# A change to a kernel

A Trainium2 kernel in raw Bass. Each change is traced through the code before it is run; then its result is given, and at the end why.

## The inputs

From the reference program:

~~~python
kernel_name = 'mk_xattn_ffn_d2_seqx_r4_5eabf1'
~~~

The reference program's inputs, by name, type and shape:

~~~text
x: float32 [16, 256, 256]
ctx_1024: float32 [16, 256, 256]
mask_1x1xSxS2_if1: int32 [1, 1, 256, 256]
L0_xattn_Wq: float32 [256, 256]
L0_xattn_bq: float32 [256]
L0_xattn_Wk: float32 [256, 256]
L0_xattn_bk: float32 [256]
L0_xattn_Wv: float32 [256, 256]
L0_xattn_bv: float32 [256]
L0_xattn_Wo: float32 [256, 256]
L0_xattn_bo: float32 [256]
L0_ffn_router_w: float32 [256, 16]
L0_ffn_router_b: float32 [16]
L0_ffn_gate_up_proj: float32 [16, 256, 512]
L0_ffn_gate_up_bias: float32 [16, 512]
L0_ffn_down_proj: float32 [16, 256, 256]
L0_ffn_down_bias: float32 [16, 256]
L1_xattn_Wq: float32 [256, 256]
L1_xattn_bq: float32 [256]
L1_xattn_Wk: float32 [256, 256]
L1_xattn_bk: float32 [256]
L1_xattn_Wv: float32 [256, 256]
L1_xattn_bv: float32 [256]
L1_xattn_Wo: float32 [256, 256]
L1_xattn_bo: float32 [256]
L1_ffn_w_gate: int32 [768, 256]
L1_ffn_w_up: int32 [768, 256]
L1_ffn_w_down: int32 [256, 768]
~~~

## The kernel

This version passes the check below. Parts that the changes do not touch are left out, as marked.

~~~python
from contextlib import ExitStack
import numpy as np
import concourse.bass as bass
from concourse import mybir
ALU = mybir.AluOpType
ACT = mybir.ActivationFunctionType
F32 = mybir.dt.float32
F32R = mybir.dt.float32r
F16 = mybir.dt.float16
BF16 = mybir.dt.bfloat16
I32 = mybir.dt.int32
U32 = mybir.dt.uint32
AX_X = mybir.AxisListType.X
P = 128
D = 256
KC = D // P
TOKENS = 4096
H = 16
E = 16
DH = D // H
UNIT = 256
UNITS = TOKENS // UNIT
QT = UNIT // P
EPS = 1e-5
MSTEP = 32768.0
# ... lines 26 to 31 stand in the diff
        @block.gpsimd
# ... lines 33 to 43 stand in the diff
        ps_s = ctx.enter_context(nc.psum_tensor(f"{tag}_ps_s", [P, 2, QT, UNIT], F32))
        ps_t = ctx.enter_context(nc.psum_tensor(f"{tag}_ps_t", [P, 2, QT, UNIT], F32))
        ps_o = ctx.enter_context(nc.psum_tensor(f"{tag}_ps_o", [P, 2, 2, UNIT], F32))
        ps_a = ctx.enter_context(nc.psum_tensor(f"{tag}_ps_a", [P, 2, UNIT], F32))
        ps_b = ctx.enter_context(nc.psum_tensor(f"{tag}_ps_b", [P, 2, UNIT], F32))
        w_raw = sb("w_raw", [P, 4, D])
        wq = sb("wq", [P, 2, KC, D], F32R)
        wk = sb("wk", [P, 2, KC, D], F32R)
        wv = sb("wv", [P, 2, KC, D], F32R)
        wo = sb("wo", [P, 2, 4, D], F32R)
        bq = sb("bq", [P, 2])
        bk = sb("bk", [P, 2])
        bv = sb("bv", [P, D])
# ... lines 57 to 64 stand in the diff
        cin = sb("cin", [P, 2, KC, UNIT])
        chi = sb("chi", [P, 2, KC, UNIT], F32R)
        clo = sb("clo", [P, 2, KC, UNIT], F32R)
        qs = sb("qs", [P, 2, 8, UNIT], F16)
        ks = sb("ks", [P, 2, 8, UNIT], F16)
        v1 = sb("v1", [P, 2, QT, H, 32])
        stats = sb("stats", [P, QT, 6])
        mv = sb("mv", [P, QT, 2])
        rstd = sb("rstd", [P, QT])
        xn = sb("xn", [P, QT, D])
        xhi = sb("xhi", [P, KC, UNIT], F32R)
        xlo = sb("xlo", [P, KC, UNIT], F32R)
# ... lines 77 to 85 stand in the diff
        yout = sb("yout", [P, 2, QT, D])
        w_loaded = sem("w_loaded")
# ... lines 88 to 93 stand in the diff
            @block.sync
            def _(sp):
                sp.dma_start(bq[:], w["bq"]).then_inc(const_loaded, 16)
# ... lines 97 to 104 stand in the diff
                    sp.dma_start(w_raw[:, 0:4 if name == "wo" else 2, :], w[name]).then_inc(w_loaded, 16)
            @block.gpsimd
            def _(pool):
                nc.gpsimd.memset(ident[:], 0.0).then_inc(gp, 1)
                nc.gpsimd.memset(ident16[:], 0.0).then_inc(gp, 1)
                nc.gpsimd.memset(v1[:], 1.0).then_inc(gp, 1)
                nc.gpsimd.memset(half[:], -0.5).then_inc(gp, 1)
                pool.wait_ge(gp, 4)
                for m in (ident, ident16):
                    nc.gpsimd.affine_select(out=m[:], in_=m[:], compare_op=ALU.not_equal, fill=1.0, base=0,
                                            pattern=[[-1, P]], channel_multiplier=1).then_inc(gp, 1)
# ... lines 116 to 122 stand in the diff
                    dve.wait_ge(w_loaded, 16 * (n + 1))
                    if name == "wq":
                        nc.vector.tensor_scalar(w_raw[:, 0:c], w_raw[:, 0:c], DH ** -0.5, None, ALU.mult).then_inc(const_ready, 1)
                        done += 1
                        dve.wait_ge(const_ready, done)
                    nc.vector.tensor_copy(dst[:, 0], w_raw[:, 0:c]).then_inc(const_ready, 1)
# ... lines 129 to 137 stand in the diff
        xn_done = sem("xn_done"); xt_done = sem("xt_done"); xhi_done = sem("xhi_done"); xlo_done = sem("xlo_done")
        chi_done = sem("chi_done"); clo_done = sem("clo_done"); xbo_done = sem("xbo_done")
        q_done = sem("q_done"); k_done = sem("k_done"); v_done = sem("v_done")
        qh_done = sem("qh_done"); ql_done = sem("ql_done"); kh_done = sem("kh_done"); kl_done = sem("kl_done")
        v1_done = sem("v1_done"); qs_stacked = sem("qs_stacked"); ks_stacked = sem("ks_stacked")
        s_done = sem("s_done"); max_done = sem("max_done"); mtr_done = sem("mtr_done"); mh_done = sem("mh_done")
# ... lines 144 to 156 stand in the diff
            step(-2, 0, False, False, True)
            step(-1, 1, False, True, True)
            with eng.Fori(0, UNITS // 2 - 1) as r:
# ... lines 160 to 163 left out
        def start(eng, sems):
            for s in sems:
                eng.sem_inc(s, CREDIT)
        with nc.Block() as block:
            @block.sync
            def _(sp):
                def load(u, b):
                    sp.wait_ge(xn_done, c1 + 2 * (u - 1))
                    sp.wait_ge(xbo_done, c1 + u - 1)
                    for q, view in enumerate(x_in(u)):
                        sp.dma_start(xin[:, b, q], view).then_inc(x_loaded[b], 16)
                    sp.wait_ge(clo_done, c1 + u - 1)
                    sp.sem_inc(apart, 1)
                    sp.dma_start(cin[:, b], ctx_t(u)).then_inc(ctx_loaded[b], 16)
                def step(u, b, t, s, p):
                    if not s and not t:
                        load(0, 0)
                        load(1, 1)
                    if s:
# ... lines 183 to 189 stand in the diff
                            sp.wait_ge(st_done, c1 + 16 * u + 16)
                            sp.sem_inc(apart, 1)
                        for dst, stacked, hi, lo, hi_done, lo_done, order in (
                                (qs, qs_stacked, 0, 1, qh_done, ql_done, (0, 2, 1)),
                                (ks, ks_stacked, 2, 3, kh_done, kl_done, (0, 1, 2))):
                            parts = (hi, lo, hi) if dst is qs else (hi, hi, lo)
                            sp.wait_ge(hi_done, c1 + u + 3)
                            for n in order:
                                if parts[n] == lo:
                                    sp.wait_ge(lo_done, c1 + u + 3)
                                for par in range(2):
                                    row = 64 * par + 16 * n
# ... lines 202 to 221 left out
                for b in range(2):
                    sp.wait_ge(stored[b], 16 + 32 * (UNITS // 2))
            @block.gpsimd
# ... lines 225 to 231 stand in the diff
                    pool.wait_ge(xn_done, c1 + 2 * n)
                    pool.sem_inc(apart, 1)
# ... lines 234 to 245 stand in the diff
                        last = nc.gpsimd.tensor_tensor(xbo[:, b, q], xin[:, b, q], bo[:], ALU.add)
                    last.then_inc(xbo_done, 1)
                run_units(pool, step)
            @block.scalar
            def _(act):
                start(act, counters["act"])
# ... lines 252 to 370 stand in the diff
                                                           bv[:].rearrange("p (h d) -> p h d", d=DH), ALU.add)
                        last.then_inc(v1_done, 1)
                    if t:
                        dve.wait_ge(wo_done, c1 + u + 1)
                        dve.wait_ge(xbo_done, c1 + u + 1)
# ... lines 376 to 380 left out
                        nc.vector.tensor_tensor(yout[:, b], ps_b[:], xbo[:, b], ALU.add).then_inc(y_done, 1)
                run_units(dve, step)
            @block.tensor
            def _(pe):
                start(pe, counters["pe"])
                def three(out, pairs):
                    ops = [(x, y) for ah, al, bh, bl in pairs for x, y in ((ah, bh), (ah, bl), (al, bh))]
                    for i, (x, y) in enumerate(ops):
                        last = nc.tensor.matmul(out, x, y, start=i == 0, stop=i == len(ops) - 1)
# ... lines 390 to 459 stand in the diff
                        last.then_inc(v_done, 1)
# ... lines 461 to 472 stand in the diff
def routed_experts(nc, x_in, x_out, w):
    T = TOKENS // P
    C = 4
    CH = T // C
    K = 4
    R = SLOT_ROWS
# ... lines 479 to 482 left out
    with ExitStack() as ctx:
        def sb(name, shape, dt=F32):
            return ctx.enter_context(nc.sbuf_tensor(f"ex_{name}", shape, dt))
        def sem(name):
            return ctx.enter_context(nc.semaphore(f"ex_{name}"))
# ... lines 488 to 495 left out
        ident = sb("ident", [P, P]); ident16 = sb("ident16", [P, P], F16)
        apart = sem("apart")
        with ExitStack() as rctx:
            def rt(name, shape, dt=F32):
                return rctx.enter_context(nc.sbuf_tensor(f"rt_{name}", shape, dt))
            def rsem(name):
                return rctx.enter_context(nc.semaphore(f"rt_{name}"))
# ... lines 503 to 505 left out
            ps_t = rctx.enter_context(nc.psum_tensor("rt_ps_t", [P, 512], F32))
# ... lines 507 to 512 left out
            xin = rt("xin", [P, 2, C, D]); xn = rt("xn", [P, 2, C, D]); xh = rt("xh", [P, 2, C, 2, D], F16)
# ... lines 514 to 520 left out
            stats_done = rsem("stats_done"); mv_done = rsem("mv_done"); var_done = rsem("var_done"); rstd_done = rsem("rstd_done")
            xn_done = rsem("xn_done"); hi_done = rsem("hi_done"); lo_done = rsem("lo_done")
            xt_done = rsem("xt_done"); xt_copied = rsem("xt_copied"); lg_done = rsem("lg_done"); lg_added = rsem("lg_added")
# ... lines 524 to 530 left out
            with nc.Block() as block:
# ... lines 532 to 652 left out
                def _(pe):
# ... lines 654 to 667 left out
                    for s in (xt_done, lg_done):
                        pe.sem_inc(s, CREDIT)
                    chunks(pe, step)
            ex = rt("ex", [P, T, K]); total = rt("total", [P, T])
# ... lines 672 to 678 stand in the diff
            step_done = rsem("step_done"); ex_done = rsem("ex_done"); took_done = rsem("took_done"); rank_done = rsem("rank_done")
            lanes_done = rsem("lanes_done"); groups_done = rsem("groups_done"); added = rsem("added"); inverted = rsem("inverted")
            with nc.Block() as block:
                @block.vector
                def _(dve):
                    n = 0
                    def then(ins):
                        nonlocal n
                        n += 1
                        ins.then_inc(step_done, 1)
                        dve.wait_ge(step_done, n)
                    nc.vector.tensor_tensor(ex[:], best[:, :, 0:K], best[:, :, 0:1].to_broadcast([P, T, K]), ALU.subtract).then_inc(ex_done, 1)
# ... lines 691 to 707 left out
                    then(nc.vector.reduce_sum(tiles[:], over[:], axis=AX_X))
                    then(nc.vector.tensor_tensor_scan(end[:], one_e[:], tiles[:], 0.0, ALU.mult, ALU.add))
                    then(nc.vector.tensor_tensor(first[:], end[:], tiles[:], ALU.subtract))
                    then(nc.vector.tensor_scalar(first[:], first[:], float(R), None, ALU.mult))
                    then(nc.vector.tensor_tensor(rank[:], upto[:].rearrange("p e t -> p t e"), sums[:], ALU.subtract))
                    then(nc.vector.tensor_tensor(rank[:], rank[:], ps_r[:, 1].rearrange("p (t e) -> p t e", e=E), ALU.add))
                    then(nc.vector.tensor_tensor(rank[:], rank[:], first[:].unsqueeze(1).to_broadcast([P, T, E]), ALU.add))
# ... lines 715 to 728 stand in the diff
                            dve.wait_ge(added, t - 3)
                        nc.vector.tensor_tensor(at_lane[:, s], lanef[:, t].unsqueeze(2).to_broadcast([P, K, P]),
                                                row_iota[:].unsqueeze(1).to_broadcast([P, K, P]), ALU.is_equal).then_inc(lanes_done, 1)
                        for k in range(K):
                            nc.vector.tensor_scalar(at_group[:, s, k], half_iota[:], groupf[:, t, k:k + 1], token_id[:, t:t + 1],
                                                    ALU.is_equal, ALU.mult).then_inc(groups_done, 1)
                    then(nc.vector.tensor_tensor(past[:], end[0:1].unsqueeze(1).to_broadcast([1, TILES, E]),
# ... lines 736 to 759 left out
        with ExitStack() as cctx:
            def cb(name, shape, dt=F32):
                return cctx.enter_context(nc.sbuf_tensor(f"cp_{name}", shape, dt))
            def csem(name):
                return cctx.enter_context(nc.semaphore(f"cp_{name}"))
# ... lines 765 to 768 left out
            rows = cb("rows", [P, 2, 2, 2 * D], F16)
# ... lines 770 to 776 left out
            y_done = csem("y_done"); y_copied = csem("y_copied")
# ... lines 778 to 790 left out
            def at(i, each=1):
# ... lines 792 to 903 left out
        with ExitStack() as mctx:
            def mb(name, shape, dt=F32):
                return mctx.enter_context(nc.sbuf_tensor(f"cb_{name}", shape, dt))
            def msem(name):
                return mctx.enter_context(nc.semaphore(f"cb_{name}"))
            ps_s = mctx.enter_context(nc.psum_tensor("cb_ps_s", [P, 2, 512], F32))
# ... lines 910 to 998 left out
def gated_ffn(nc, x_in, x_out, w):
    U = 512
    UN = TOKENS // U
    QT = U // P
    HC = 768 // P
    S = float(np.float32(1.0 / 127.0))
    with ExitStack() as ctx:
        def sb(name, shape, dt=F32):
            return ctx.enter_context(nc.sbuf_tensor(f"ff_{name}", shape, dt))
        def sem(name):
            return ctx.enter_context(nc.semaphore(f"ff_{name}"))
# ... lines 1010 to 1017 left out
        ident = sb("ident", [P, P]); half = sb("half", [P, QT])
        xin = sb("xin", [P, 2, QT, D])
        xres = sb("xres", [P, 2, QT, D])
        stats = sb("stats", [P, QT, 6]); mv = sb("mv", [P, QT, 2]); rstd = sb("rstd", [P, QT])
        xn = sb("xn", [P, QT, D])
        xhi = sb("xhi", [P, KC, U], F32R); xlo = sb("xlo", [P, KC, U], F32R)
# ... lines 1024 to 1061 left out
        c1 = CREDIT
        x_loaded = [sem("x_loaded0"), sem("x_loaded1")]
        res_loaded = [sem("res_loaded0"), sem("res_loaded1")]
        stats_done = sem("stats_done"); mv_done = sem("mv_done"); rs1 = sem("rs1"); rstd_done = sem("rstd_done")
        xn_done = sem("xn_done"); xt_done = sem("xt_done"); xhi_done = sem("xhi_done"); xlo_done = sem("xlo_done")
# ... lines 1067 to 1086 left out
        with nc.Block() as block:
# ... lines 1088 to 1200 left out
            def _(pe):
                start(pe, counters["pe"])
                def step(u, b, n, g, d):
                    for j in range(HC):
# ... lines 1205 to 1214 left out
                        if d and j < 4:
# ... lines 1216 to 1218 left out
                            toks = slice(j * P, j * P + P)
# ... lines 1220 to 1232 left out
def build(nc, ins, out, only=None):
    x = ins["x"]
    scratch = lambda name: nc.dram_tensor(name, [TOKENS, D], F32, kind="Internal").ap()
    x1 = out if only == "L0" else scratch("x1")
    x2 = out if only == "MOE" else scratch("x2")
    x3 = out if only == "L1" else scratch("x3")
    def natural(a):
        return lambda u: [a[bass.ds(u * UNIT + q * P, P), :] for q in range(2)]
    def wide(a):
        return lambda u: a[bass.ds(u * 512, 512), :].rearrange("(q p) d -> p q d", p=P)
    def by_position(a):
        v = a.rearrange("(b n) d -> n b d", b=16)
        return lambda u: [v[bass.ds(u * 16 + 8 * q, 8)] for q in range(2)]
    def weights(layer):
        w = {n: ins[f"{layer}_{n}"] for n in ("wq", "wk", "wv", "wo", "bq", "bk", "bv", "bo")}
        for n in ("wq", "wk", "wv", "wo"):
            w[n] = w[n].rearrange("(c p) n -> p c n", p=P)
        return w
    def tiles(a):
        return a.rearrange("(q p) k -> p q k", p=P)
# ... lines 1253 to 1263 stand in the diff
def layout(i):
    a = {"x": i["x"].reshape(TOKENS, D)}
    ctx = i["ctx_1024"]
    a["ctxT0"] = ctx.transpose(2, 0, 1).reshape(D, TOKENS)
# ... lines 1268 to 1275 stand in the diff
            a[f"{layer}_b{n}"] = i[f"{layer}_xattn_b{n}"][_ORDER].reshape(2, P).T
        a[f"{layer}_wv"] = i[f"{layer}_xattn_Wv"].T
        wo = np.zeros((H, 2, DH, D), np.float32)
        wo[:, 0] = i[f"{layer}_xattn_Wo"].T.reshape(H, DH, D)
        a[f"{layer}_wo"] = wo.reshape(2 * D, D)
# ... lines 1281 to 1293 left out
def kernel(**inputs):
# ... lines 1295 to 1298 left out
    ins = {k[3:]: nc.dram_tensor(k, v.shape, mybir.dt.from_np(v.dtype), kind="ExternalInput").ap() for k, v in arrays.items()}
# ... lines 1300 to 1303 left out
~~~

## The check

Each version is built for the chip and then run in the instruction-level simulator with its race detector on. The run must end, and the outputs must be finite and agree with the reference within bounds. A version can fail by a data race, a semaphore race, a deadlock, NaN or inf, wrong values, a read of memory that it has not written, or a refusal by the build. The simulator fills memory that was never written with NaN and refuses most reads of bytes that still belong to an earlier tile.

## Change 1, to the kernel above

~~~diff
--- before.py
+++ after.py
@@ -26,6 +26,7 @@
 MASKED = 65280.0 * MSTEP
 SLOT_ROWS = 256
 TILES = 80
+LAG = 3
 CREDIT = 16
 def clear(nc, sems):
     with nc.Block() as block:
@@ -33,11 +34,14 @@
         def _(pool):
             for s in sems:
                 pool.sem_clear(s)
-def attention(nc, tag, x_in, x_out, ctx_t, w, mask_q, mask_k):
+def attention(nc, tag, x_in, x_out, ctx_t, w, masks, kinds):
     with ExitStack() as ctx:
         def sb(name, shape, dt=F32):
             return ctx.enter_context(nc.sbuf_tensor(f"{tag}_{name}", shape, dt))
         sems = []
+        span = P if kinds else UNIT
+        rows_s = 48 + (8 if kinds else 0)
+        rows_t = rows_s + 2
         def sem(name):
             sems.append(ctx.enter_context(nc.semaphore(f"{tag}_{name}")))
             return sems[-1]
@@ -57,8 +61,9 @@
         bo = sb("bo", [P, D])
         ident = sb("ident", [P, P])
         ident16 = sb("ident16", [P, P], BF16)
-        mraw = sb("mraw", [P, 2, QT, UNIT], I32)
-        mbias = sb("mbias", [P, 2, QT, UNIT], BF16)
+        if masks:
+            mraw = sb("mraw", [P, 2, QT, UNIT], I32)
+            mbias = sb("mbias", [P, 2, QT, UNIT], BF16)
         half = sb("half", [P, QT])
         xin = sb("xin", [P, 2, QT, D])
         xbo = sb("xbo", [P, 2, QT, D])
@@ -77,9 +82,9 @@
         nat = sb("nat", [P, 4, 2, UNIT], F16)
         mx = sb("mx", [P, QT, H])
         mt = sb("mt", [H, 2, UNIT], F16)
-        pt = sb("pt", [P, 4, QT, UNIT])
-        rec = sb("rec", [P, 2, UNIT])
-        recs = sb("recs", [P, 2, UNIT])
+        pt = sb("pt", [P, 8, QT, span])
+        rec = sb("rec", [P, UNIT])
+        recs = sb("recs", [P, UNIT])
         an = sb("an", [P, 2, UNIT])
         ahi = sb("ahi", [P, 4, UNIT], F32R)
         alo = sb("alo", [P, 4, UNIT], F32R)
@@ -88,6 +93,8 @@
         w_used = sem("w_used")
         const_loaded = sem("const_loaded")
         const_ready = sem("const_ready")
+        ks_set = sem("ks_set")
+        kinds_loaded = sem("kinds_loaded")
         gp = sem("gp_setup")
         apart = sem("apart")
         with nc.Block() as block:
@@ -97,8 +104,14 @@
                 sp.dma_start(bk[:], w["bk"]).then_inc(const_loaded, 16)
                 sp.dma_start(bv[:], w["bv"].partition_broadcast(P)).then_inc(const_loaded, 16)
                 sp.dma_start(bo[:], w["bo"].partition_broadcast(P)).then_inc(const_loaded, 16)
-                sp.dma_start(mraw[:, 0], mask_q).then_inc(const_loaded, 16)
-                sp.dma_start(mraw[:, 1], mask_k).then_inc(const_loaded, 16)
+                for i in range(2):
+                    if masks:
+                        sp.dma_start(mraw[:, i], masks[i]).then_inc(const_loaded, 16)
+                if kinds:
+                    sp.wait_ge(ks_set, 2)
+                    for par in range(2):
+                        for dst, rows in zip((qs, ks), kinds):
+                            sp.dma_start(dst[64 * par + 48:64 * par + 56].rearrange("p b j t -> p (b j t)"), rows).then_inc(kinds_loaded, 16)
                 for n, name in enumerate(("wq", "wk", "wv", "wo")):
                     if n:
                         sp.wait_ge(w_used, n)
@@ -116,7 +129,7 @@
             @block.vector
             def _(dve):
                 for top in (32, 96):
-                    nc.vector.memset(ks[top:top + 32], -MSTEP)
+                    nc.vector.memset(ks[top:top + 32], -MSTEP).then_inc(ks_set, 1)
                 done = 0
                 for n, (name, dst) in enumerate((("wq", wq), ("wk", wk), ("wv", wv), ("wo", wo))):
                     c = 4 if name == "wo" else 2
@@ -129,9 +142,12 @@
                     done += 1
                     dve.wait_ge(const_ready, done)
                     nc.vector.tensor_tensor(dst[:, 1], w_raw[:, 0:c], dst[:, 0].bitcast(F32), ALU.subtract).then_inc(w_used, 1)
-                dve.wait_ge(const_loaded, 96)
+                dve.wait_ge(const_loaded, 96 if masks else 64)
+                if kinds:
+                    dve.wait_ge(kinds_loaded, 64)
                 nc.vector.tensor_scalar(bq[:], bq[:], DH ** -0.5, None, ALU.mult)
-                nc.vector.tensor_scalar(mbias[:], mraw[:], 0.0, -MASKED, ALU.is_equal, ALU.mult)
+                if masks:
+                    nc.vector.tensor_scalar(mbias[:], mraw[:], 0.0, -MASKED, ALU.is_equal, ALU.mult)
         c1 = CREDIT
         x_loaded = [sem("x_loaded0"), sem("x_loaded1")]; ctx_loaded = [sem("ctx_loaded0"), sem("ctx_loaded1")]
         stats_done = sem("stats_done"); mv_done = sem("mv_done"); rs1 = sem("rs1"); rstd_done = sem("rstd_done")
@@ -144,13 +160,13 @@
         ml_done = sem("ml_done"); m_stacked = sem("m_stacked")
         st_done = sem("st_done"); exp_done = sem("exp_done"); pv_done = sem("pv_done")
         rec_done = sem("rec_done"); recs_done = sem("recs_done"); an_done = sem("an_done")
-        ahi_done = sem("ahi_done"); alo_done = sem("alo_done"); wo_done = sem("wo_done"); y_done = sem("y_done")
+        ahi_done = sem("ahi_done"); alo_done = sem("alo_done"); alo3_done = sem("alo3_done"); wo_done = sem("wo_done"); y_done = sem("y_done")
         stored = [sem("stored0"), sem("stored1")]
         counters = {
             "act": [xhi_done, qh_done, kh_done, mh_done, exp_done, ahi_done],
-            "dve": [stats_done, mv_done, xn_done, xlo_done, ql_done, kl_done, v1_done, max_done, ml_done,
-                    rec_done, recs_done, an_done, alo_done, y_done],
-            "pool": [rs1, rstd_done, chi_done, clo_done, xbo_done],
+            "dve": [stats_done, mv_done, xlo_done, ql_done, kl_done, v1_done, max_done, ml_done,
+                    rec_done, recs_done, an_done, alo3_done, y_done],
+            "pool": [rs1, rstd_done, xn_done, chi_done, clo_done, xbo_done, alo_done],
             "pe": [xt_done, q_done, k_done, v_done, s_done, mtr_done, st_done, pv_done, wo_done],
         }
         def run_units(eng, step):
@@ -183,7 +199,7 @@
                         for i, done in ((0, mh_done), (1, ml_done)):
                             sp.wait_ge(done, c1 + u + 2)
                             for par in range(2):
-                                row = 64 * par + 48 + i
+                                row = 64 * par + rows_s + i
                                 sp.dma_start(qs[row:row + 1, 1 - b], mt[8 * par:8 * par + 8, i, :]).then_inc(m_stacked, 16)
                     if p:
                         if t:
@@ -225,7 +241,12 @@
             def _(pool):
                 start(pool, counters["pool"])
                 def step(u, b, t, s, p):
+                    def part_low(g):
+                        pool.wait_ge(ahi_done, c1 + 4 * u + g + 1)
+                        nc.gpsimd.tensor_tensor(alo[:, g], an[:, g % 2], ahi[:, g].bitcast(F32), ALU.subtract).then_inc(alo_done, 1)
                     if not p:
+                        for g in range(3 if t else 0):
+                            part_low(g)
                         return
                     n = u + 2
                     pool.wait_ge(mv_done, c1 + 2 * n + 2)
@@ -234,12 +255,20 @@
                     nc.gpsimd.tensor_scalar(rstd[:], mv[:, :, 1], EPS, None, ALU.add).then_inc(rs1, 1)
                     pool.wait_ge(rs1, c1 + n + 1)
                     nc.gpsimd.tensor_tensor(rstd[:], rstd[:], half[:], ALU.pow).then_inc(rstd_done, 1)
+                    pool.wait_ge(rstd_done, c1 + n + 1)
+                    pool.wait_ge(xt_done, c1 + n)
+                    pool.sem_inc(apart, 1)
+                    for q in range(QT):
+                        nc.gpsimd.tensor_scalar(xn[:, q], xin[:, b, q], mv[:, q, 0:1], rstd[:, q:q + 1],
+                                                ALU.subtract, ALU.mult).then_inc(xn_done, 1)
                     pool.wait_ge(ctx_loaded[b], (n - b) * 8 + 16)
                     pool.wait_ge(v_done, c1 + n - 1)
                     pool.sem_inc(apart, 1)
                     nc.gpsimd.tensor_copy(chi[:, b], cin[:, b]).then_inc(chi_done, 1)
                     pool.wait_ge(chi_done, c1 + n + 1)
                     nc.gpsimd.tensor_tensor(clo[:, b], cin[:, b], chi[:, b].bitcast(F32), ALU.subtract).then_inc(clo_done, 1)
+                    for g in range(3 if t else 0):
+                        part_low(g)
                     pool.wait_ge(x_loaded[b], (n - b) * 16 + 32)
                     pool.wait_ge(y_done, c1 + n - 1)
                     for q in range(QT):
@@ -252,119 +281,111 @@
                 def step(u, b, t, s, p):
                     def exps(h):
                         act.wait_ge(st_done, c1 + 16 * u + h + 1)
-                        act.wait_ge(pv_done, c1 + 16 * u + h - 3)
-                        nc.scalar.activation(pt[:, h % 4], ps_t[:, h % 2], ACT.Exp).then_inc(exp_done, 1)
+                        act.wait_ge(pv_done, c1 + 4 * u + h // 4 - 1)
+                        nc.scalar.activation(pt[:, h % 8], ps_t[:, h % 2, :, 0:span], ACT.Exp).then_inc(exp_done, 1)
                     def part_high(g):
-                        act.wait_ge(an_done, c1 + 2 * u + g + 1)
+                        act.wait_ge(an_done, c1 + 4 * u + g + 1)
                         act.wait_ge(wo_done, c1 + u)
-                        nc.scalar.copy(ahi[:, 2 * g:2 * g + 2], an[:]).then_inc(ahi_done, 1)
-                    for h in range(H):
-                        if t:
-                            exps(h)
-                        if h == 9 and p:
+                        nc.scalar.copy(ahi[:, g], an[:, g % 2]).then_inc(ahi_done, 1)
+                    def project_high(part, done, ps, bias, high_done):
+                        if s or t:
+                            act.wait_ge(qs_stacked, 96 * (u + 2))
+                            act.wait_ge(ks_stacked, 96 * (u + 2))
+                        act.wait_ge(done, c1 + u + 3)
+                        for m in range(2):
+                            last = nc.scalar.activation(nat[:, part, m], ps[:, m], ACT.Identity, bias=bias[:, m:m + 1])
+                        last.then_inc(high_done, 1)
+                    for step_h in range(H + LAG):
+                        if s and step_h == 18:
+                            act.wait_ge(mtr_done, c1 + u + 2)
+                            if t:
+                                act.wait_ge(m_stacked, 64 * (u + 1))
+                            nc.scalar.activation(mt[:, 0, :], ps_a[0:H, 0, :], ACT.Copy, scale=1.0 / MSTEP).then_inc(mh_done, 1)
+                        if t and step_h >= LAG:
+                            exps(step_h - LAG)
+                        if p and step_h == 9:
                             act.wait_ge(xt_done, c1 + u + 3)
                             act.wait_ge(q_done, c1 + u + 2)
                             nc.scalar.copy(xhi[:], ps_a[:]).then_inc(xhi_done, 1)
-                        if h == 12 and t:
-                            part_high(0)
-                    if s:
-                        act.wait_ge(mtr_done, c1 + u + 2)
-                        if not t:
-                            pass
-                        else:
-                            act.wait_ge(m_stacked, 64 * (u + 1))
-                        nc.scalar.activation(mt[:, 0, :], ps_b[0:H, 0, :], ACT.Copy, scale=1.0 / MSTEP).then_inc(mh_done, 1)
+                        if p and step_h == 12:
+                            project_high(0, q_done, ps_a, bq, qh_done)
+                        if p and step_h == 14:
+                            project_high(2, k_done, ps_b, bk, kh_done)
+                        if t and step_h in (11, 15):
+                            part_high((step_h - 11) // 4)
                     if t:
-                        part_high(1)
-                    if p:
-                        if s or t:
-                            act.wait_ge(qs_stacked, 96 * (u + 2))
-                            act.wait_ge(ks_stacked, 96 * (u + 2))
-                        act.wait_ge(q_done, c1 + u + 3)
-                        for m in range(2):
-                            last = nc.scalar.activation(nat[:, 0, m], ps_a[:, m], ACT.Identity, bias=bq[:, m:m + 1])
-                        last.then_inc(qh_done, 1)
-                        act.wait_ge(k_done, c1 + u + 3)
-                        for m in range(2):
-                            last = nc.scalar.activation(nat[:, 2, m], ps_b[:, m], ACT.Identity, bias=bk[:, m:m + 1])
-                        last.then_inc(kh_done, 1)
+                        part_high(2)
+                        part_high(3)
                 run_units(act, step)
             @block.vector
             def _(dve):
                 start(dve, counters["dve"])
                 def step(u, b, t, s, p):
                     n = u + 2
-                    def norm_a(g):
-                        dve.wait_ge(pv_done, c1 + 16 * u + 8 * g + 8)
-                        dve.wait_ge(recs_done, c1 + 2 * u + g)
-                        nc.vector.reciprocal(rec[:], ps_o[:, g]).then_inc(rec_done, 1)
-                    def norm_b(g):
-                        dve.wait_ge(rec_done, c1 + 2 * u + g + 1)
-                        dve.wait_ge(an_done, c1 + 2 * u + g)
+                    def normalise(g):
+                        dve.wait_ge(pv_done, c1 + 4 * u + g + 1)
+                        dve.wait_ge(recs_done, c1 + 4 * u + g)
+                        nc.vector.reciprocal(rec[:], ps_o[:, g % 2, g // 2]).then_inc(rec_done, 1)
+                        dve.wait_ge(rec_done, c1 + 4 * u + g + 1)
+                        dve.wait_ge(an_done, c1 + 4 * u + g)
                         dve.sem_inc(apart, 1)
                         nc.vector.stream_shuffle(recs[:], rec[:], [16 + i % 16 for i in range(32)]).then_inc(recs_done, 1)
-                        dve.wait_ge(recs_done, c1 + 2 * u + g + 1)
-                        dve.wait_ge(ahi_done, c1 + 2 * u + g)
-                        dve.wait_ge(alo_done, c1 + 2 * u + g)
-                        nc.vector.tensor_tensor(an[:], ps_o[:, g], recs[:], ALU.mult).then_inc(an_done, 1)
-                    def part_low(g):
-                        dve.wait_ge(ahi_done, c1 + 2 * u + g + 1)
-                        nc.vector.tensor_tensor(alo[:, 2 * g:2 * g + 2], an[:], ahi[:, 2 * g:2 * g + 2].bitcast(F32),
-                                                ALU.subtract).then_inc(alo_done, 1)
-                    for h in range(H):
-                        if s:
+                        dve.wait_ge(recs_done, c1 + 4 * u + g + 1)
+                        dve.wait_ge(ahi_done, c1 + 4 * u + g - 1)
+                        if g < 2:
+                            dve.wait_ge(alo_done, c1 + 3 * u)
+                            dve.wait_ge(alo3_done, c1 + u)
+                        else:
+                            dve.wait_ge(alo_done, c1 + 3 * u + g - 1)
+                        nc.vector.tensor_tensor(an[:, g % 2], ps_o[:, g % 2, g // 2], recs[:], ALU.mult).then_inc(an_done, 1)
+                    def project_low(part, hi_done, ps, bias, stacked, lo_done):
+                        dve.wait_ge(hi_done, c1 + n + 1)
+                        if s or t:
+                            dve.wait_ge(stacked, 96 * n)
+                        for m in range(2):
+                            last = nc.vector.scalar_tensor_tensor(nat[:, part, m], ps[:, m], bias[:, m:m + 1],
+                                                                  nat[:, part - 1, m], ALU.add, ALU.subtract)
+                        last.then_inc(lo_done, 1)
+                    for h in range(H + LAG):
+                        if s and h < H:
                             dve.wait_ge(s_done, c1 + 16 * (u + 1) + h + 1)
                             if h == 0:
                                 dve.wait_ge(mtr_done, c1 + u + 1)
-                            nc.vector.reduce_max(mx[:, :, 8 * (h % 2) + h // 2], ps_s[:, h % 2], AX_X).then_inc(max_done, 1)
+                            nc.vector.reduce_max(mx[:, :, 8 * (h % 2) + h // 2], ps_s[:, h % 2, :, 0:span], AX_X).then_inc(max_done, 1)
                         if p and h == 1:
                             dve.wait_ge(x_loaded[b], (n - b) * 16 + 32)
                             for q in range(QT):
                                 nc.vector.bn_stats(stats[:, q], xin[:, b, q]).then_inc(stats_done, 1)
                             for q in range(QT):
                                 dve.wait_ge(stats_done, c1 + 2 * n + 1 + q)
-                                dve.wait_ge(rstd_done, c1 + n)
+                                dve.wait_ge(xn_done, c1 + 2 * n)
                                 dve.sem_inc(apart, 1)
                                 nc.vector.bn_aggr(mv[:, q], stats[:, q]).then_inc(mv_done, 1)
-                        if p and h == 4:
-                            dve.wait_ge(rstd_done, c1 + n + 1)
-                            dve.wait_ge(xt_done, c1 + n)
-                            for q in range(QT):
-                                nc.vector.tensor_scalar(xn[:, q], xin[:, b, q], mv[:, q, 0:1], rstd[:, q:q + 1],
-                                                        ALU.subtract, ALU.mult).then_inc(xn_done, 1)
-                        if p and h == 9:
+                        if p and h == 10:
                             dve.wait_ge(xhi_done, c1 + n + 1)
                             dve.wait_ge(q_done, c1 + n)
                             nc.vector.tensor_tensor(xlo[:], ps_a[:], xhi[:].bitcast(F32), ALU.subtract).then_inc(xlo_done, 1)
-                        if t and h == 10:
-                            norm_a(0)
-                        if t and h == 11:
-                            norm_b(0)
-                        if t and h == 13:
-                            part_low(0)
+                        if p and h == 13:
+                            project_low(1, qh_done, ps_a, bq, qs_stacked, ql_done)
+                        if p and h == 15:
+                            project_low(3, kh_done, ps_b, bk, ks_stacked, kl_done)
+                        if t and h in (9, 13):
+                            normalise((h - 9) // 4)
                     if s:
                         dve.wait_ge(mh_done, c1 + u + 2)
                         if t:
                             dve.wait_ge(m_stacked, 64 * (u + 1))
-                        nc.vector.scalar_tensor_tensor(mt[:, 1, :], ps_b[0:H, 0, :], 1.0 / MSTEP, mt[:, 0, :],
+                        nc.vector.scalar_tensor_tensor(mt[:, 1, :], ps_a[0:H, 0, :], 1.0 / MSTEP, mt[:, 0, :],
                                                        ALU.mult, ALU.subtract).then_inc(ml_done, 1)
                     if t:
-                        norm_a(1)
-                        norm_b(1)
-                        part_low(1)
+                        normalise(2)
+                        normalise(3)
+                        dve.wait_ge(ahi_done, c1 + 4 * u + 4)
+                        nc.vector.tensor_tensor(alo[:, 3], an[:, 1], ahi[:, 3].bitcast(F32), ALU.subtract).then_inc(alo3_done, 1)
                     if p:
-                        for part, done, hi_done, ps, bias, lo_done in (
-                                (1, q_done, qh_done, ps_a, bq, ql_done), (3, k_done, kh_done, ps_b, bk, kl_done)):
-                            dve.wait_ge(hi_done, c1 + n + 1)
-                            if s or t:
-                                dve.wait_ge(qs_stacked if part == 1 else ks_stacked, 96 * n)
-                            for m in range(2):
-                                last = nc.vector.scalar_tensor_tensor(nat[:, part, m], ps[:, m], bias[:, m:m + 1],
-                                                                      nat[:, part - 1, m], ALU.add, ALU.subtract)
-                            last.then_inc(lo_done, 1)
                         dve.wait_ge(v_done, c1 + n + 1)
                         if t:
-                            dve.wait_ge(pv_done, c1 + 16 * u + 16)
+                            dve.wait_ge(pv_done, c1 + 4 * u + 4)
                         for q in range(QT):
                             last = nc.vector.tensor_tensor(v1[:, b, q, :, 0:DH],
                                                            ps_a[:, q].rearrange("p (h d) -> p h d", d=DH),
@@ -390,70 +411,83 @@
                     return last
                 def step(u, b, t, s, p):
                     n = u + 2
-                    def values(h):
-                        pe.wait_ge(exp_done, c1 + 16 * u + h + 1)
-                        if h % 8 == 0:
-                            pe.wait_ge(an_done, c1 + 2 * u + h // 8 - 1)
-                        j, i = h % 4, h // 4
+                    def values(g):
+                        pe.wait_ge(exp_done, c1 + 16 * u + 4 * g + 4)
+                        pe.wait_ge(an_done, c1 + 4 * u + g - 1)
                         for kt in range(QT):
-                            last = nc.tensor.matmul(ps_o[32 * j:32 * j + 32, i // 2, i % 2], v1[:, b, kt, h],
-                                                    pt[:, h % 4, kt], start=kt == 0, stop=kt == QT - 1,
-                                                    tile_position=(0, 32 * j))
+                            for j in range(4):
+                                h = 4 * g + j
+                                out = ps_o[32 * j:32 * j + 32, g % 2, g // 2]
+                                if kinds:
+                                    last = nc.tensor.matmul(out[:, kt * P:kt * P + P], v1[:, b, kt, h], pt[:, h % 8, kt],
+                                                            start=True, stop=True, tile_position=(0, 32 * j))
+                                else:
+                                    last = nc.tensor.matmul(out, v1[:, b, kt, h], pt[:, h % 8, kt],
+                                                            start=kt == 0, stop=kt == QT - 1, tile_position=(0, 32 * j))
                         last.then_inc(pv_done, 1)
-                    for h in range(H):
-                        base = 64 * (h % 2)
-                        if s:
+                    for step_h in range(H + LAG):
+                        if s and step_h < H:
+                            h, base = step_h, 64 * (step_h % 2)
                             if h == 0:
                                 pe.wait_ge(qs_stacked, 96 * (u + 2))
                                 pe.wait_ge(ks_stacked, 96 * (u + 2))
                             pe.wait_ge(max_done, c1 + 16 * (u + 1) + h - 1)
                             for q in range(QT):
-                                nc.tensor.matmul(ps_s[:, h % 2, q], ident16[:], mbias[:, 0, q], start=True, stop=False)
-                                last = nc.tensor.matmul(ps_s[:, h % 2, q], qs[base:base + 48, 1 - b, h // 2, q * P:q * P + P],
-                                                        ks[base:base + 48, 1 - b, h // 2, :], start=False, stop=True)
+                                if masks:
+                                    nc.tensor.matmul(ps_s[:, h % 2, q], ident16[:], mbias[:, 0, q], start=True, stop=False)
+                                seen = slice(q * P, q * P + P) if kinds else slice(0, UNIT)
+                                last = nc.tensor.matmul(ps_s[:, h % 2, q, 0:span], qs[base:base + rows_s, 1 - b, h // 2, q * P:q * P + P],
+                                                        ks[base:base + rows_s, 1 - b, h // 2, seen], start=not masks, stop=True)
                             last.then_inc(s_done, 1)
-                        if t:
+                        if t and step_h >= LAG:
+                            h = step_h - LAG
+                            base = 64 * (h % 2)
                             if h == 0:
                                 pe.wait_ge(m_stacked, 64 * (u + 1))
                             pe.wait_ge(exp_done, c1 + 16 * u + h - 1)
                             for k in range(QT):
-                                nc.tensor.matmul(ps_t[:, h % 2, k], ident16[:], mbias[:, 1, k], start=True, stop=False)
-                                last = nc.tensor.matmul(ps_t[:, h % 2, k], ks[base:base + 50, b, h // 2, k * P:k * P + P],
-                                                        qs[base:base + 50, b, h // 2, :], start=False, stop=True)
+                                if masks:
+                                    nc.tensor.matmul(ps_t[:, h % 2, k], ident16[:], mbias[:, 1, k], start=True, stop=False)
+                                seen = slice(k * P, k * P + P) if kinds else slice(0, UNIT)
+                                last = nc.tensor.matmul(ps_t[:, h % 2, k, 0:span], ks[base:base + rows_t, b, h // 2, k * P:k * P + P],
+                                                        qs[base:base + rows_t, b, h // 2, seen], start=not masks, stop=True)
                             last.then_inc(st_done, 1)
-                            if h >= 2:
-                                if h == 2:
+                            if h in (5, 9, 13):
+                                if h == 5:
                                     pe.wait_ge(v1_done, c1 + u + 1)
-                                values(h - 2)
-                        if p and h == 7:
+                                values((h - 5) // 4)
+                        if p and step_h == 7:
                             pe.wait_ge(xn_done, c1 + 2 * n + 2)
                             pe.wait_ge(v1_done, c1 + n)
                             for q in range(QT):
                                 for c in range(KC):
                                     last = nc.tensor.transpose(ps_a[:, c, q * P:q * P + P], xn[:, q, c * P:c * P + P], ident[:])
                             last.then_inc(xt_done, 1)
+                        if p and step_h == 11:
+                            pe.wait_ge(xlo_done, c1 + n + 1)
+                            for m in range(2):
+                                cols = slice(m * P, m * P + P)
+                                last = three(ps_a[:, m], [(wq[:, 0, c, cols], wq[:, 1, c, cols], xhi[:, c], xlo[:, c]) for c in range(KC)])
+                            last.then_inc(q_done, 1)
+                        if p and step_h == 13:
+                            pe.wait_ge(clo_done, c1 + n + 1)
+                            pe.wait_ge(y_done, c1 + u)
+                            for m in range(2):
+                                cols = slice(m * P, m * P + P)
+                                last = three(ps_b[:, m], [(wk[:, 0, c, cols], wk[:, 1, c, cols], chi[:, b, c], clo[:, b, c]) for c in range(KC)])
+                            last.then_inc(k_done, 1)
+                        if s and step_h == 17:
+                            pe.wait_ge(max_done, c1 + 16 * (u + 1) + 16)
+                            pe.wait_ge(ql_done, c1 + n + 1 if p else c1 + n)
+                            pe.wait_ge(v1_done, c1 + n)
+                            for q in range(QT):
+                                last = nc.tensor.transpose(ps_a[0:H, 0, q * P:q * P + P], mx[:, q, :], ident[:])
+                            last.then_inc(mtr_done, 1)
                     if t:
-                        values(14)
-                        values(15)
-                    if s:
-                        pe.wait_ge(max_done, c1 + 16 * (u + 1) + 16)
-                        pe.wait_ge(y_done, c1 + u)
-                        for q in range(QT):
-                            last = nc.tensor.transpose(ps_b[0:H, 0, q * P:q * P + P], mx[:, q, :], ident[:])
-                        last.then_inc(mtr_done, 1)
+                        values(3)
                     if p:
-                        pe.wait_ge(xlo_done, c1 + n + 1)
-                        for m in range(2):
-                            cols = slice(m * P, m * P + P)
-                            last = three(ps_a[:, m], [(wq[:, 0, c, cols], wq[:, 1, c, cols], xhi[:, c], xlo[:, c]) for c in range(KC)])
-                        last.then_inc(q_done, 1)
-                        pe.wait_ge(clo_done, c1 + n + 1)
+                        pe.wait_ge(ql_done, c1 + n + 1)
                         pe.wait_ge(ml_done, c1 + u + 2 if s else c1)
-                        for m in range(2):
-                            cols = slice(m * P, m * P + P)
-                            last = three(ps_b[:, m], [(wk[:, 0, c, cols], wk[:, 1, c, cols], chi[:, b, c], clo[:, b, c]) for c in range(KC)])
-                        last.then_inc(k_done, 1)
-                        pe.wait_ge(ql_done, c1 + n + 1)
                         for q in range(QT):
                             toks = slice(q * P, q * P + P)
                             last = three(ps_a[:, q], [(chi[:, b, c, toks], clo[:, b, c, toks], wv[:, 0, c], wv[:, 1, c]) for c in range(KC)])
@@ -461,12 +495,14 @@
                     if t:
                         if p:
                             pe.wait_ge(kl_done, c1 + n + 1)
-                        elif s:
-                            pe.wait_ge(ml_done, c1 + u + 2)
-                        pe.wait_ge(alo_done, c1 + 2 * u + 2)
+                        pe.wait_ge(alo_done, c1 + 3 * u + 3)
                         for q in range(QT):
                             toks = slice(q * P, q * P + P)
-                            last = three(ps_b[:, q], [(ahi[:, i, toks], alo[:, i, toks], wo[:, 0, i], wo[:, 1, i]) for i in range(4)])
+                            for g in range(4):
+                                if g == 3 and q == 0:
+                                    pe.wait_ge(alo3_done, c1 + u + 1)
+                                for i, (x, y) in enumerate(((ahi, 0), (ahi, 1), (alo, 0))):
+                                    last = nc.tensor.matmul(ps_b[:, q], x[:, g, toks], wo[:, y, g], start=g + i == 0, stop=g + i == 5)
                         last.then_inc(wo_done, 1)
                 run_units(pe, step)
         clear(nc, sems)
@@ -672,7 +708,7 @@
             hot = rt("hot", [P, T, K, E]); prod = rt("prod", [P, T, K, E]); took = rt("took", [P, T, E], BF16)
             sums = rt("sums", [P, T, E]); upto = rt("upto", [P, E, T]); rank = rt("rank", [P, T, E])
             over = rt("over", [P, E, E]); tiles = rt("tiles", [P, E]); end = rt("end", [P, E]); first = rt("first", [P, E])
-            posf = rt("posf", [P, T, K]); lane = rt("lane", [P, T, K], U32); group = rt("group", [P, T, K], U32)
+            posf = rt("posf", [P, T, K]); lane = rt("lane", [P, T, K], U32);
             lanef = rt("lanef", [P, T, K], F16); groupf = rt("groupf", [P, T, K])
             past = rt("past", [1, TILES, E]); owner = rt("owner", [1, TILES]); tokenf = rt("tokenf", [P, NH])
             at_lane = rt("at_lane", [P, 4, K, P], F16); at_group = rt("at_group", [P, 4, K, NH], F16)
@@ -715,14 +751,10 @@
                     then(nc.vector.tensor_tensor(prod[:], hot[:], rank[:].unsqueeze(2).to_broadcast([P, T, K, E]), ALU.mult))
                     then(nc.vector.reduce_sum(posf[:], prod[:], axis=AX_X))
                     then(nc.vector.tensor_copy(pos[:], posf[:]))
-                    nc.vector.tensor_scalar(lane[:], pos[:], P - 1, None, ALU.bitwise_and).then_inc(step_done, 1)
-                    then(nc.vector.tensor_scalar(group[:], pos[:], 7, None, ALU.logical_shift_right))
-                    n += 1
-                    dve.wait_ge(step_done, n)
-                    nc.vector.tensor_copy(lanef[:], lane[:]).then_inc(step_done, 1)
-                    then(nc.vector.tensor_copy(groupf[:], group[:]))
-                    n += 1
-                    dve.wait_ge(step_done, n)
+                    then(nc.vector.tensor_scalar(lane[:], pos[:], P - 1, None, ALU.bitwise_and))
+                    then(nc.vector.tensor_copy(lanef[:], lane[:]))
+                    then(nc.vector.tensor_tensor(groupf[:], posf[:], lanef[:], ALU.subtract))
+                    then(nc.vector.tensor_scalar(groupf[:], groupf[:], 1.0 / P, None, ALU.mult))
                     for t in range(T):
                         s = t % 4
                         if t >= 4:
@@ -1253,11 +1285,11 @@
     def ctx_units(a):
         return lambda u: a[:, bass.ds(u * UNIT, UNIT)].rearrange("(c p) t -> p c t", p=P)
     if only in (None, "L0"):
-        attention(nc, "l0", natural(x), natural(x1), ctx_units(ins["ctxT0"]), weights("L0"), tiles(ins["mask"]), tiles(ins["maskT"]))
+        attention(nc, "l0", natural(x), natural(x1), ctx_units(ins["ctxT0"]), weights("L0"), (tiles(ins["mask"]), tiles(ins["maskT"])), None)
     if only in (None, "MOE"):
         routed_experts(nc, ins["x1in"] if only else x1, x2, ins)
     if only in (None, "L1"):
-        attention(nc, "l1", by_position(ins["x1in"] if only else x2), by_position(x3), ctx_units(ins["ctxT1"]), weights("L1"), tiles(ins["near"]), tiles(ins["near"]))
+        attention(nc, "l1", by_position(ins["x1in"] if only else x2), by_position(x3), ctx_units(ins["ctxT1"]), weights("L1"), None, (ins["kinds_q"], ins["kinds_k"]))
     if only in (None, "FFN"):
         gated_ffn(nc, wide(ins["x1in"] if only else x3), wide(out), ins)
 _ORDER = np.array([(4 * jj + 2 * m + par) * DH + d for m in range(2) for par in range(2) for d in range(DH) for jj in range(4)])
@@ -1268,8 +1300,9 @@
     a["ctxT1"] = ctx.transpose(2, 1, 0).reshape(D, TOKENS)
     a["mask"] = i["mask_1x1xSxS2_if1"][0, 0]
     a["maskT"] = a["mask"].T
-    pos = np.arange(UNIT) // 16
-    a["near"] = (pos[:, None] == pos[None, :]).astype(np.int32)
+    at = np.tile(np.arange(8)[:, None] == np.arange(P)[None, :] // 16, (1, 2 * 8 * UNIT // P))
+    a["kinds_q"] = np.where(at, MSTEP, 0).astype(np.float16)
+    a["kinds_k"] = np.where(at, 0, -MASKED / MSTEP).astype(np.float16)
     for layer in ("L0", "L1"):
         for n in ("q", "k"):
             a[f"{layer}_w{n}"] = i[f"{layer}_xattn_W{n}"].T[:, _ORDER]
~~~

### Trace

1. Hunks in diff order.
   - `LAG = 3` is added. `attention` takes `masks, kinds` and sets `span`, `rows_s`, `rows_t`.
   - `mraw`/`mbias` become conditional. `pt` becomes `[P, 8, QT, span]`; `rec`/`recs` become `[P, UNIT]`.
   - New semaphores are `ks_set`, `kinds_loaded` and `alo3_done`. Kind rows are loaded into rows 48..55 of `qs`/`ks`.
   - The max rows move to `64 * par + rows_s + i`.
   - Pool gains `xn` and `alo` groups 0..2; the credit lists follow.
   - ACT, DVE and PE are reordered: groups of four heads, a lag of three, max transpose in `ps_a`.
   - The `Wo` product runs group by group. Routing computes `groupf` by subtraction. `layout` makes `kinds_q`/`kinds_k`.

2. Setup. `const_loaded` gets four DMAs, 64, plus 32 with masks, 96: `96 if masks else 64` agrees. `kinds_loaded` gets 2 × 2 × 16 = 64, the waited value. Could a kind DMA land before the memset of `ks[32:64]`? `sp.wait_ge(ks_set, 2)` follows both memsets, which DVE issues before any wait. Destination `[8, 2*8*256]` = `[8, 4096]`; source 128 × 32 = 4096 columns, float16 on both sides. Rows 56 and 57 of `ks` keep -MSTEP, and `qs` rows 56, 57 receive the max before the transposed scores read 58 rows.

3. Mask arithmetic in L1. A token pair of different kinds meets 32768 × -65280 = -MASKED, and a pair of one kind meets 0. 65280 is a multiple of 32, so float16 holds it exactly. A 128-token block holds eight kinds of 16 tokens, and no kind crosses a block, so only diagonal blocks are needed. `seen`, `0:span` and `out[:, kt * P:kt * P + P]` pick the same block for keys, queries and values. `start=not masks` is True there, so no old sum is added.

4. Space. L0 `pt` is 8·2·256·4 = 16384 bytes, up 8192; `rec` and `recs` give back 2048. Adding the printed tiles gives about 120 KiB per partition, far from the limit. PSUM is unchanged at 2+2+2+1+1 = 8 banks.

5. `xn` on Pool. Does `xn` overwrite data still being transposed? `pool.wait_ge(xt_done, c1 + n)` covers units 0..n-1. Its reads of `mv` follow `mv_done`; `rstd` follows `rstd_done`; `xin` follows `x_loaded` through DVE's statistics. `bn_aggr` now waits `xn_done, c1 + 2 * n`, so `mv` cannot change under Pool's older reads. The credit for `xn_done` moved to Pool's list. Pool touches SBUF only, and both pointer scalars are fp32.

6. `ps_o`. Group g goes to bank g%2, half g//2. `values(2)` rewrites bank 0 while group 0 may still be read? It waits `an_done` 4u+1, which says group 0 is normalised. At a unit's start, g=0 waits 4u-1, meaning group 2 of the former unit, bank 0. g=1 waits 4u, group 3, bank 1. So PE and DVE never share a bank. The kt-outer loop opens four groups in one bank, each on its own quadrant `32 * j`; the Trainium skill's PSUM page says the clearing acts per bank and quadrant, so no group erases another.

7. `pt`. Head h uses slot h%8, last used by h-8. The wait `4u + h//4 - 1` for h=8 is 4u+1, so group 0 is consumed; for h=0 it is 4u-1, so group 2 of the former unit, slots 0..3, is consumed. Closed.

8. `an` slots and `alo`. g=0 waits ahi 4u-1 and alo 3u, so former group 2 is read. g=1 waits ahi 4u and `alo3_done` u, former group 3. g=2 waits 4u+1 and 3u+1; g=3 waits 4u+2 and 3u+2. `rec` and `recs` are guarded by `recs_done` and `an_done`. Writes of `alo` follow `ahi_done`, and ACT's `ahi` write waits `wo_done, c1 + u`.

9. `ps_a` in a full step: transpose, q, max transpose, v. Transpose waits `v1_done` c1+n. q waits `xlo_done`, itself after `xhi_done`. Max transpose waits `ql_done` n+1, which follows `qh_done`. v waits `ml_done` u+2. At u=14 without p, the max transpose waits 16 units of `ql_done` and `v1_done`. Each DVE read follows ACT's, through the `hi` semaphores.

10. `ps_b`. k waits `y_done` c1+u, and `Wo` waits `kl_done`. At u=14 and 15 no k runs, and the old `y_done`-related waits of the max transpose are gone. Can `Wo` overwrite `ps_b` before the former `yout` read? PE waits `alo_done` 3u+3, which follows `ahi_done`, then `an_done` of unit u. That `an` is issued on DVE after the former `yout` instruction. The skill's PSUM page names VectorE's queue strict FIFO, and its Vector page has a next operation start after the pipe empties. The ordering holds.

11. Deadlock, full step.
    - PE trip 8 runs `values(0)` on exps 0..3, ACT trips 3..6. DVE trip 9 normalises group 0; ACT trip 11 splits it.
    - PE trip 11 needs `xlo` from DVE trip 10, which needs ACT trip 9, which needs PE trip 7.
    - PE trip 12 needs exps up to 7, ACT trip 10. DVE trip 13 needs q's high part, ACT 12, and `pv_done` 4u+2 from PE 12.
    - PE 15 needs max 13, taken before DVE's trip-13 waits.
    - PE 17 needs exps through 12, ACT trip 15, and max 15. ACT 15's later split needs DVE 13.
    - ACT 18 needs PE 17. DVE's tail needs ACT 18, then Pool's `part_low(0)` and `(1)`, which Pool reaches after `clo`.
    - Group 3 needs exps 15, then ACT's last split, `alo3`, PE's v after `ml_done`, then `Wo`.
    
    Every arrow points to earlier work. Sync waits only on these; its omitted lines 202 to 221 are not judged.

12. First and last trips. u=-2 has only p: PE's `y_done` wait is 14, below the credit 16, and `part_low` runs zero times. u=-1 runs scores with `qs_stacked` 96, one unit. u=15 has t alone: Pool takes its `not p` branch and runs g=0..2.

13. `Wo` flags: `g + i == 0` only at the first product, `g + i == 5` only at g=3, i=2. The `alo3_done` wait stands before the first use of group 3.

14. Routing. `lane` is pos & 127, exact in F16; posf - lanef is a multiple of 128 below 2^24, so × 1/128 is exact. Each step uses `then`, which waits. Nothing printed still uses `group`.

15. Weighing. No step ended in a fault. The riskiest new access is `Wo` into `ps_b` at u=14, ordered by the chain `an_done`, `ahi_done`, `alo_done` behind `pe.wait_ge(alo_done, c1 + 3 * u + 3)`. The forecast is that the run ends with agreeing outputs.

Verdict before the run: it passes the check (chance of passing: 83 in 100).

### Result

The version passed the check.

## Why change 1 passed

A near version failed with a data race:

~~~text
PsumBankConflict: PSUM bank conflict (core 0): PE WRITE(l0_ps_o) and the earlier DVE READ(l0_ps_o) both use PSUM bank 5, partitions 0-31, and nothing orders them: the earlier instruction is DVE instruction #85 and engine PE is only synchronized with DVE instructions through #81.
Prior Instruction I-1296 : DVE Reciprocal wait:S[l0_recs_done]>=R[DVE_tmp_1261] out=[dt.float32@l0_rec_set:[[256, 128], [1, 256]]] in=[dt.float32@l0_ps_o_set+512:[[1024, 128], [1, 256]]]  update:S[l0_rec_done]++1
[cut]
~~~

From that version to this one:

~~~diff
--- before.py
+++ after.py
@@ -268,4 +268,6 @@
                     pool.wait_ge(chi_done, c1 + n + 1)
                     nc.gpsimd.tensor_tensor(clo[:, b], cin[:, b], chi[:, b].bitcast(F32), ALU.subtract).then_inc(clo_done, 1)
+                    for g in range(3 if t else 0):
+                        part_low(g)
                     pool.wait_ge(x_loaded[b], (n - b) * 16 + 32)
                     pool.wait_ge(y_done, c1 + n - 1)
@@ -273,6 +275,4 @@
                         last = nc.gpsimd.tensor_tensor(xbo[:, b, q], xin[:, b, q], bo[:], ALU.add)
                     last.then_inc(xbo_done, 1)
-                    for g in range(3 if t else 0):
-                        part_low(g)
                 run_units(pool, step)
             @block.scalar
@@ -326,5 +326,5 @@
                         dve.wait_ge(pv_done, c1 + 4 * u + g + 1)
                         dve.wait_ge(recs_done, c1 + 4 * u + g)
-                        nc.vector.reciprocal(rec[:], ps_o[:, g // 2, g % 2]).then_inc(rec_done, 1)
+                        nc.vector.reciprocal(rec[:], ps_o[:, g % 2, g // 2]).then_inc(rec_done, 1)
                         dve.wait_ge(rec_done, c1 + 4 * u + g + 1)
                         dve.wait_ge(an_done, c1 + 4 * u + g)
@@ -338,5 +338,5 @@
                         else:
                             dve.wait_ge(alo_done, c1 + 3 * u + g - 1)
-                        nc.vector.tensor_tensor(an[:, g % 2], ps_o[:, g // 2, g % 2], recs[:], ALU.mult).then_inc(an_done, 1)
+                        nc.vector.tensor_tensor(an[:, g % 2], ps_o[:, g % 2, g // 2], recs[:], ALU.mult).then_inc(an_done, 1)
                     def project_low(part, hi_done, ps, bias, stacked, lo_done):
                         dve.wait_ge(hi_done, c1 + n + 1)
@@ -414,9 +414,9 @@
                     def values(g):
                         pe.wait_ge(exp_done, c1 + 16 * u + 4 * g + 4)
-                        pe.wait_ge(an_done, c1 + 4 * u + g - 3)
+                        pe.wait_ge(an_done, c1 + 4 * u + g - 1)
                         for kt in range(QT):
                             for j in range(4):
                                 h = 4 * g + j
-                                out = ps_o[32 * j:32 * j + 32, g // 2, g % 2]
+                                out = ps_o[32 * j:32 * j + 32, g % 2, g // 2]
                                 if kinds:
                                     last = nc.tensor.matmul(out[:, kt * P:kt * P + P], v1[:, b, kt, h], pt[:, h % 8, kt],
~~~

The place most likely to break is `ps_o`, where PE writes one group of four heads while DVE reads another. `out = ps_o[32 * j:32 * j + 32, g % 2, g // 2]` puts neighbouring groups in different banks. `pe.wait_ge(an_done, c1 + 4 * u + g - 1)` holds PE until group g-2, the last user of that bank, has been normalised.

The near version indexed `g // 2, g % 2`, so groups 2 and 3 shared a bank, and waited `g - 3`, which for g=3 is 4u. In the message, DVE's reciprocal reads `l0_ps_o_set+512`. Counted in elements of the 1024-element row, that is the second bank's first half, group 2 there. The PE write in the same bank 5 is likely group 3. The new wait for g=3 is 4u+2, and group 2 now lies in the other bank.

The deciding rule is in the message and on the Trainium skill's PSUM page: PE and DVE must not touch one bank and quadrant unordered.

The near version also ran `part_low` after `pool.wait_ge(y_done, c1 + n - 1)`. With n = u+2 that awaits unit u's own `y_done`, which needs `alo_done`: a cycle, not run. The new order removes it.

On a chip. No chip run of this version is shown, and a pass in the simulator leaves that open.

The trace in hindsight. The forecast was right. Step 6 decided it, with the bank map and the waits 4u-1, 4u and 4u+1. Step 11 places `part_low` after `clo`, without naming the `y_done` wait behind it.

Step 10 is false where it says the Vector page "has a next operation start after the pipe empties": that page adds "A next op that is not held starts earlier". At u=14 the order also comes through Pool, which at u=13 waits `y_done` c1+14 before unit 14's `part_low`. At u=15 only DVE's own order is printed. The pass settles this for the checker alone.

Step 11 leaves Sync's lines 202 to 221 unjudged, and step 12's last trips rest on left-out lines of `run_units`.

To carry over. When a change regroups matmul outputs in PSUM, map each group to its bank and check that the writer's wait covers the last reader of any group in that bank, not only of the same half. When work moves to another engine's queue, check that no wait ahead of it needs that work's own result.
